# A change to a kernel

A Trainium2 kernel in raw Bass. Each change is traced through the code before it is run; then its result is given, and at the end why.

## The inputs

From the reference program:

~~~python
kernel_name = 'mk_seq_postln_d1_jaxref_r4_1a4246'
~~~

The reference program's inputs, by name, type and shape:

~~~text
L0_attn_hidden_states: float32 [16, 512, 256]
L0_attn_Wq: float32 [256, 256]
L0_attn_Wk: float32 [256, 256]
L0_attn_Wv: float32 [256, 256]
L0_attn_Wb: float32 [4, 256]
L0_attn_qconv_w: float32 [256, 4]
L0_attn_kconv_w: float32 [256, 4]
L0_attn_vconv_w: float32 [256, 4]
L0_attn_fir_short_w: float32 [4, 64, 3]
L0_attn_fir_long_w: float32 [4, 64, 63]
L0_attn_gate_w1: float32 [512, 288]
L0_attn_gate_b1: float32 [512]
L0_attn_gate_w2: float32 [16, 512]
L0_attn_log_temp: float32 [4]
L0_attn_base_bias: float32 [4, 4]
L0_attn_floor_raw: float32 [4, 4]
L0_attn_onorm_w: float32 [64]
L0_attn_Wo: float32 [256, 256]
L0_ffn_router_w: float32 [256, 8]
L0_ffn_router_b: float32 [8]
L0_ffn_we_gate: float32 [8, 256, 256]
L0_ffn_we_up: float32 [8, 256, 256]
L0_ffn_we_down: float32 [8, 256, 256]
~~~

## The kernel

This version passes the check below. Parts that the changes do not touch are left out, as marked.

~~~python
from contextlib import ExitStack
import concourse.bass as bass
from concourse import mybir
F32 = mybir.dt.float32
F32R = mybir.dt.float32r
BF16 = mybir.dt.bfloat16
U32 = mybir.dt.uint32
I32 = mybir.dt.int32
ALU = mybir.AluOpType
ACT = mybir.ActivationFunctionType
AX = mybir.AxisListType
P = 128
BATCH, SEQ, D = 16, 512, 256
HEADS, DH = 4, 64
TOKENS = BATCH * SEQ
TILES = TOKENS // P
TPB = SEQ // P
CH = D // P
# ... lines 19 to 26 left out
def need(eng, sem, value):
    if isinstance(value, int) and value <= 0:
        return
    eng.wait_ge(sem, value)
def hold(eng, sem, value):
    need(eng, sem, value)
    if not isinstance(value, int):
# ... lines 34 to 41 left out
def conv_and_fir(nc, t):
    G = BATCH * CH
    HALF = P // 2
    TB, RV, NF, XB, LAG = 8, 4, 3, 4, 4
    QUAD = OCT // 2
    OCTETS = D // OCT
    with ExitStack() as ctx:
        def sb(name, shape, dt=F32):
            return ctx.enter_context(nc.sbuf_tensor("A_" + name, shape, dt))
# ... lines 51 to 53 left out
        def sem(name):
            sems.append(nc.alloc_semaphore(name="A_" + name))
            return sems[-1]
# ... lines 57 to 65 left out
        work = sb("work", [P, XB * CH * SEQ + 2 * SEQ + 3 * (HALF + SEQ) + 3 * SEQ])
# ... lines 67 to 69 left out
        place = [0]
        def part(n):
            place[0] += n
            return work[:, place[0] - n:place[0]]
        x_t = part(XB * CH * SEQ).rearrange("p (u c n) -> p u c n", u=XB, c=CH)
# ... lines 75 to 83 left out
        x_in = [sem(f"x_in{i}") for i in range(XB)]
# ... lines 85 to 104 left out
        def turned_range(n):
            s, m = n // CH, n % CH
            return slice(m * P, (m + 1) * P), slice(s * TPB, (s + 1) * TPB)
        with nc.Block() as block:
            @block.sync
            def _(sp):
# ... lines 111 to 114 left out
                for s in range(BATCH + LAG):
                    if s < BATCH:
                        need(sp, projected, CH * (s - XB + 1))
                        sp.dma_start(x_t[:, s % XB], xd[:, :, s * SEQ:(s + 1) * SEQ]).then_inc(x_in[s % XB], 16)
                    q = s - LAG
                    if q >= 0:
                        rows = slice(q * TPB, (q + 1) * TPB)
# ... lines 122 to 168 left out
            def _(pe):
                pe.wait_ge(weights_in, 48)
                pe.wait_ge(pool_ok, 3)
                def project(n):
                    s, m = n // CH, n % CH
                    pe.wait_ge(x_in[s % XB], 16 * (s // XB + 1))
                    need(pe, taps, 3 * (n - 1))
                    for c in range(CH):
                        mm = nc.tensor.matmul(ps_x[n % 2][:], wv[:, c, m * P:(m + 1) * P],
                                              x_t[:, s % XB, c, :], start=c == 0, stop=c == CH - 1)
# ... lines 179 to 320 left out
NEXP, TOPK = 8, 2
# ... lines 322 to 330 left out
ROW = D + 8
TOK2, SECOND, LEAN = D, D + 1, D + 2
# ... lines 333 to 339 left out
def delta_and_gate(nc, t, keep):
    with ExitStack() as ctx:
        def sb(name, shape, dt=F32):
            return ctx.enter_context(nc.sbuf_tensor("B_" + name, shape, dt))
        def ps(name, shape=(P, 512)):
            return ctx.enter_context(nc.psum_tensor("B_ps_" + name, list(shape), F32))
        def sem(name):
            return ctx.enter_context(nc.semaphore("B_" + name))
# ... lines 348 to 355 left out
        before = sb("before", [P, P], BF16); ones = sb("ones", [P, P], BF16)
# ... lines 357 to 380 left out
        rl = sb("rl", [P, PT, NEXP]); mx8 = sb("mx8", [P, PT, 8]); mi8 = sb("mi8", [P, PT, 8], U32)
# ... lines 382 to 396 left out
        sl_in = [sem(f"short_long_in{i}") for i in range(2)]; x_in = [sem(f"x_in{i}") for i in range(2)]
# ... lines 398 to 431 left out
        def hp(h):
            return slice((h % 2) * DH, (h % 2 + 1) * DH)
        with nc.Block() as block:
            @block.sync
            def _(sp):
# ... lines 437 to 463 left out
                def load_x1(i):
                    hold(sp, scattered, 16 * PT * TOPK * i)
                    hold(sp, x1_out, 32 * i)
                    for b in range(2):
                        r = bass.ds(i * PT + b * TPB, TPB)
                        sp.dma_start(x1[:, b, :, 0:D], tok("x")[:, r, :]).then_inc(x_in[b], 16)
# ... lines 470 to 479 left out
                def solve_dmas(p):
                    for k in a_kept:
                        hold(sp, k, 4 * (p + 1))
                    for k in range(NBLK):
                        s = slice(k * BLK, (k + 1) * BLK)
# ... lines 485 to 488 left out
                def solved_dmas(p):
# ... lines 490 to 495 left out
                    for k in (1, 3):
                        s = slice(k * BLK, (k + 1) * BLK)
# ... lines 498 to 508 left out
                def step(i, has_prev, has_next, has_after):
                    load_xg(i, 0)
                    if has_prev:
                        store_x1(i - 1)
                    load_xg(i, 1)
                    if has_next:
                        solve_dmas(i + 1)
                    if has_after:
                        load_xa(i + 2)
                    if has_next:
                        solved_dmas(i + 1)
                    if has_next:
                        load_v(i + 1)
                    load_x1(i)
                    if has_next:
                        load_paths(i + 1)
                step(0, False, True, True)
                with sp.Fori(1, PAIRS - 2) as i:
                    step(i, True, True, True)
                step(PAIRS - 2, True, True, False)
                step(PAIRS - 1, True, False, False)
# ... lines 530 to 536 left out
            def _(pool):
# ... lines 538 to 579 left out
                def scatter(i):
                    pool.wait_ge(rt, RT * (i + 1))
                    pool.wait_ge(leaned, i + 1)
                    pool.nop(nofuse=True)
                    dispatch(pool, t, x1, slot_u, scattered)
# ... lines 585 to 590 left out
                def step(i, has_prev, has_next):
                    if has_next:
                        fill_blocks(i + 1)
                    if has_prev:
                        scatter(i - 1)
                    if has_next:
                        mask_at(i + 1)
                step(0, False, True)
                with pool.Fori(1, PAIRS - 1) as i:
                    step(i, True, True)
                step(PAIRS - 1, True, False)
                pool.wait_ge(scattered, 16 * PT * TOPK * (PAIRS - 1))
            @block.tensor
            def _(pe):
# ... lines 605 to 631 left out
                def betas(p):
                    need(pe, beta_ok, 2 * p)
                    need(pe, rn_ok, 2 * p)
                    if not isinstance(p, int) or p > 1:
# ... lines 636 to 648 left out
                def turn_k(p, j):
                    b, m = j // CH, j % CH
                    for q in range(TPB):
                        s = slice((b * TPB + q) * P, (b * TPB + q + 1) * P)
# ... lines 653 to 655 left out
                def a_products(p, jj):
                    for c in range(4):
                        s = slice((2 * jj + c // 2) * P, (2 * jj + c // 2 + 1) * P)
# ... lines 659 to 663 left out
                def at_products(p, jj):
                    for c in range(4):
                        s = slice((2 * jj + c // 2) * P, (2 * jj + c // 2 + 1) * P)
# ... lines 667 to 721 left out
                def merges(i, has_next):
# ... lines 723 to 741 left out
                    for bank, u0 in ((B4, 0), (B5, 16)):
                        for u in range(u0, u0 + 16):
                            for q in range(2):
                                s = slice(q * 64, q * 64 + 32)
# ... lines 746 to 782 left out
                def from_state(i, s):
                    pe.wait_ge(r_s, 6 * i + 2 * s)
                    for c in range(4):
                        b, m = c // 2, c % 2
                        tl = slice((b * TPB + s) * P, (b * TPB + s + 1) * P)
# ... lines 788 to 790 left out
                    for c in range(4):
                        b, m = c // 2, c % 2
                        tl = slice((b * TPB + s) * P, (b * TPB + s + 1) * P)
# ... lines 794 to 919 left out
                def rank(i):
                    pe.wait_ge(rt, RT * i + 7)
                    pe.wait_ge(rn_ok, 2 * min(i + 3, PAIRS) if isinstance(i, int) else 2 * (i + 3))
# ... lines 923 to 943 left out
                def step(i, has_prev, has_next):
                    if has_next:
                        hold(pe, x_out, 16 * (i + 1))
                        project(i + 1, 0)
                    merges(i, has_next)
                    pe.wait_ge(m_dve, 9 * (i + 1))
                    solve_rows(i, 0)
                    pe.wait_ge(m_act, 9 * (i + 1))
                    if has_prev:
                        turn_mix(i - 1)
                    recur(i, has_prev, has_next)
                    if has_next:
                        stage1b(i + 1, i - 1 if has_prev else None)
                    else:
                        router(i - 1)
                        turn_routes(i - 1)
                        rank(i - 1)
                    for b in range(2):
                        gate(i, b, has_prev, has_next)
                    if has_next:
                        at_first(i + 1)
                    for b in range(2):
                        turn_logits(i, b, has_prev, has_next)
                    if has_next:
                        at_rest(i + 1)
                step(0, False, True)
                with pe.Fori(1, PAIRS - 1) as i:
                    step(i, True, True)
                step(PAIRS - 1, True, False)
# ... lines 973 to 982 left out
            def _(act):
# ... lines 984 to 1020 left out
                def keep_routes(i):
                    act.wait_ge(rt_mm, i + 1)
                    act.wait_ge(beta_turned, min(i + 3, PAIRS) if isinstance(i, int) else i + 3)
# ... lines 1024 to 1064 left out
                def merge(i, k):
# ... lines 1066 to 1070 left out
                    if k == 0:
                        for q in range(2):
                            s = slice(q * 64, q * 64 + 32)
                            cp(z1[s, 16:32, :], c(B3[s, :]))
                    elif k == 1:
                        for q in range(2):
                            s = slice(q * 64, q * 64 + 32)
# ... lines 1078 to 1121 left out
                def lean(i):
                    act.wait_ge(rt, RT * i + 5)
                    A(x1[:].rearrange("p b t c -> p (b t) c")[:, :, LEAN], lead[:], ACT.Tanh, scale=0.5).then_inc(leaned, 1)
                def gate(i, b, has_prev):
# ... lines 1126 to 1130 left out
                    for c in range(HID_CH):
                        act.wait_ge(gate_mm, 4 * half + c + 1)
                        A(hid[:, c, :], X[c % 2][:], ACT.Gelu, bias=b1[:, c:c + 1]).then_inc(gelu_ok, 1)
                        if has_prev and b == 0 and c == 1:
                            lean(i - 1)
# ... lines 1136 to 1146 left out
                def load_solved(p):
                    hold(act, x_out, 16 * (p + 1))
                    for k in (0, 2, 1):
                        s = slice(k * BLK, (k + 1) * BLK)
# ... lines 1151 to 1153 left out
                    for k in (0, 2):
                        s = slice(k * BLK, (k + 1) * BLK)
# ... lines 1156 to 1210 left out
                def step(i, has_prev, has_next, has_after):
                    recur(i, has_prev, has_next)
                    if has_next:
                        stage1b(i + 1, i - 1 if has_prev else None)
                    else:
                        keep_routes(i - 1)
                    for b in range(2):
                        gate(i, b, has_prev)
                    if has_next:
                        keep_at(i + 1)
                    merge_and_mix(i, has_next, has_after)
                step(0, False, True, True)
                with act.Fori(1, PAIRS - 2) as i:
                    step(i, True, True, True)
                step(PAIRS - 2, True, True, False)
                step(PAIRS - 1, True, False, False)
# ... lines 1227 to 1232 left out
                lean(PAIRS - 1)
            @block.vector
            def _(dve):
# ... lines 1236 to 1251 left out
                low = slice(2 * STATS, 3 * STATS)
# ... lines 1253 to 1277 left out
                def stage1b(p, last=None, first=False):
# ... lines 1279 to 1291 left out
                    def keep_even(jj):
                        ts = slice(2 * jj, 2 * jj + 2)
# ... lines 1294 to 1311 left out
                    if last is not None:
                        place(last)
# ... lines 1314 to 1329 left out
                def merge(i, k):
# ... lines 1331 to 1335 left out
                    if k == 0:
                        for q in range(2):
                            s = slice(q * 64, q * 64 + 32)
                            cp(z1[s, 0:16, :], c(B2[s, :]))
                    elif k == 1:
                        for q in range(2):
                            s = slice(q * 64, q * 64 + 32)
# ... lines 1343 to 1360 left out
                def recur(i, has_prev, has_next):
# ... lines 1362 to 1373 left out
                    def state(s):
# ... lines 1375 to 1377 left out
                        for q in range(2):
                            hs = slice(q * DH, (q + 1) * DH)
# ... lines 1380 to 1555 left out
                def add_out(i, b):
                    dve.wait_ge(x_in[b], 16 * (i + 1))
# ... lines 1558 to 1607 left out
                def place(i):
                    c = RT * i
                    o4 = oh[:].rearrange("p (t k) e -> p t k e", k=TOPK)
                    dve.wait_ge(ranked, i + 1)
                    V.tensor_tensor(rk[:], SM[:, 2 * P:2 * P + PT * NEXP].rearrange("p (t e) -> p t e", e=NEXP),
                                    base8[:].unsqueeze(1).to_broadcast([P, PT, NEXP]), ALU.add).then_inc(rt, 1)
                    dve.wait_ge(rt, c + 8)
                    V.tensor_tensor(o4, o4, rk[:].unsqueeze(2).to_broadcast([P, PT, TOPK, NEXP]), ALU.mult).then_inc(rt, 1)
                    dve.wait_ge(rt, c + 9)
                    V.tensor_reduce(slot_f[:], oh[:], AX.X, ALU.add).then_inc(rt, 1)
                    dve.wait_ge(rt, c + 10)
                    dve.nop(nofuse=True)
                    V.tensor_copy(slot_u[:], slot_f[:]).then_inc(rt, 1)
                    V.tensor_reduce(m_sum[:], m_bf[:].rearrange("p t e -> p e t"), AX.X, ALU.add).then_inc(rt, 1)
                    dve.wait_ge(rt, c + 12)
                    V.tensor_tensor(m_acc[:], m_acc[:], m_sum[:], ALU.add).then_inc(rt, 1)
                for g in range(5):
                    taps_of(0, g)
                stage1b(0, first=True)
                solver(0)
                taps_of(1, 0)
                first_rows(0)
                for k in range(5):
                    merge(0, k)
                def step(i, has_prev, has_next, has_after):
                    recur(i, has_prev, has_next)
                    if has_next:
                        stage1b(i + 1, i - 1 if has_prev else None)
                        solver(i + 1)
                    else:
                        choose(i - 1)
                        stats(i)
                        place(i - 1)
                    merge_and_mix(i, has_next, has_after)
                step(0, False, True, True)
                with dve.Fori(1, PAIRS - 2) as i:
                    step(i, True, True, True)
                step(PAIRS - 2, True, True, False)
                step(PAIRS - 1, True, False, False)
                end = PAIRS - 1
                for b in range(2):
                    add_out(end, b)
                    row_stats(end, b)
                scale_norm(end)
                choose(end)
                place(end)
EXTRA = NEXP
NMOE = TOKENS * TOPK // P + EXTRA
SPARE = NEXP * CAP
GU = 2 * D
def experts_and_combine(nc, t, keep):
    with ExitStack() as ctx:
        def sb(name, shape, dt=F32):
            return ctx.enter_context(nc.sbuf_tensor("C_" + name, shape, dt))
        def ps(name):
            return ctx.enter_context(nc.psum_tensor("C_ps_" + name, [P, 512], F32))
        def sem(name):
            return ctx.enter_context(nc.semaphore("C_" + name))
        m_acc = keep["m_acc"]
        def parts(name, shape):
            return [sb(f"{name}_{x}", shape, F32R) for x in ("high", "low")]
        wide, narrow = NEXP * CH * GU, NEXP * CH * D
        w_parts = parts("w", [P, wide + narrow])
        wgu = [w[:, 0:wide].rearrange("p (e c n) -> p e c n", e=NEXP, c=CH) for w in w_parts]
        wd = [w[:, wide:].rearrange("p (e c n) -> p e c n", e=NEXP, c=CH) for w in w_parts]
        PRODUCTS = ((0, 0), (0, 1), (1, 0))
        WP = 6
        ident = sb("ident", [P, P]); ones = sb("ones", [P, P], BF16); zero = sb("zero", [P, NEXP + EXTRA, ROW]); inowhere = sb("inowhere", [P, NEXP + EXTRA], I32)
        i8 = sb("i8", [P, NEXP], I32); it = sb("it", [P, NMOE], I32); i64 = sb("i64", [P, TILES], I32)
        ip = sb("ip", [P, 1], I32)
        f8 = sb("f8", [P, NEXP]); ft = sb("ft", [P, NMOE]); f64 = sb("f64", [P, TILES]); fp = sb("fp", [P, 1])
        cnt = sb("cnt", [P, NEXP]); gt = sb("gt", [P, NEXP, TILES]); tiles = sb("tiles", [P, NEXP])
        below = sb("below", [P, NEXP, NEXP]); tbase = sb("tbase", [P, NEXP]); tend = sb("tend", [P, NEXP])
# ... lines 1681 to 1689 stand in the diff
        YB = 10
        FRONT = 12
        spent = [w[:].bitcast(F32) for w in w_parts]
        per_part = (wide + narrow) // (G4 * TOPK * D)
        def gx(g):
            if g < FRONT:
                flat = keep["area"][:, g * G4 * D:(g + 1) * G4 * D]
            else:
                at = (YB - per_part) * G4 * TOPK * D + (g - FRONT) * G4 * D
                flat = spent[1][:, at:at + G4 * D]
            return flat.rearrange("p (t c) -> p t c", t=G4)
        def gy(g):
            part, at = divmod(g % YB, per_part)
            return spent[part][:, at * G4 * TOPK * D:(at + 1) * G4 * TOPK * D].rearrange("p (t c) -> p t c", t=G4)
        lbn = sb("lbn", [P, 2, G4, 6]); mv = sb("mv", [P, 2, G4, 2]); rstd = sb("rstd", [P, 2, G4]); shift = sb("shift", [P, 2, G4])
        eps = sb("eps", [P, 1])
        ps_x = [ps(f"x{i}") for i in range(2)]; ps_g = [ps(f"g{i}") for i in range(2)]
        ps_a = [ps(f"a{i}") for i in range(2)]; ps_y = [ps(f"y{i}") for i in range(2)]
        w_in, pool_c, idx, counted = keep["experts_in"], sem("pool_const"), sem("tables"), sem("counted")
        tiles_ok, pads_ok, dest_ok = sem("tiles_ok"), sem("pads_ok"), sem("dest_ok")
        zero_ok, normed, rest = sem("zero_ok"), sem("normed"), sem("last_rows")
        zeroed, spare_ok = sem("pads_zeroed"), sem("spare_zeroed")
        x_in = [sem(f"x_in{i}") for i in range(XB)]; w_high, w_low, x_low, a_low = sem("w_high"), sem("w_low"), sem("x_low"), sem("a_low")
        y_out = [sem(f"y_out{i}") for i in range(2)]
        x_turned, x_kept, gu_mm, silu_ok, act_ok = (sem(n) for n in ("x_turned", "x_kept", "gu_mm", "silu_ok", "act_ok"))
        a_turned, a_kept, y_mm, y_kept = (sem(n) for n in ("a_turned", "a_kept", "y_mm", "y_kept"))
        gy_in = [sem(f"gy_in{i}") for i in range(YB)]; front_in, gx_in = sem("front_in"), [sem(f"gx_in{i}") for i in range(groups - FRONT)]
        fin, rooted, scaled = sem("final_dve"), sem("final_rooted"), sem("final_scaled")
        out_ok = sem("out")
        FIN = 2 + 2 * G4
        PL = 4
        xs = t["xs_d"]
        ytok = t["y_d"][0:TOPK * TOKENS].rearrange("(t p k) c -> p t (k c)", p=P, k=TOPK)
        tok = lambda n: t[n].rearrange("(t p) c -> p t c", p=P)
        with nc.Block() as block:
            @block.sync
            def _(sp):
                sp.wait_ge(zero_ok, 4)
                for k in range(EXTRA):
                    sp.dma_start(xs[SPARE + k * P:SPARE + (k + 1) * P, :], zero[:, NEXP + k]).then_inc(spare_ok, 16)
                sp.wait_ge(pads_ok, 1)
                for e in range(NEXP):
                    row = sp.value_load(pad_i[0:1, e:e + 1], min_val=0, max_val=NEXP * CAP - P)
                    sp.dma_start(xs[bass.ds(row, P), :], zero[:, e]).then_inc(zeroed, 16)
                sp.wait_ge(rest, 16 * PT * TOPK)
                sp.wait_ge(tiles_ok, 2)
                sp.wait_ge(zeroed, 16 * NEXP)
                sp.wait_ge(spare_ok, 16 * EXTRA)
                def load(j, q):
                    hold(sp, x_turned, j - XB + 1)
                    hold(sp, placed, PL // 2 * (j - XB) + PL - q % 2 * PL // 2)
                    row = sp.value_load(xrow_i[0:1, bass.ds(j, 1)], min_val=0, max_val=SPARE + (EXTRA - 1) * P)
                    sp.dma_start(xb[:, q], xs[bass.ds(row, P), :]).then_inc(x_in[q], 16)
                for q in range(XB):
                    load(q, q)
                with sp.Fori(1, NMOE // XB) as i:
                    for q in range(XB):
                        load(XB * i + q, q)
                def load_y(g):
                    if g >= YB:
                        sp.wait_ge(fin, FIN * (g - YB) + 2)
                    sp.dma_start(gy(g), ytok[:, g * G4:(g + 1) * G4, :]).then_inc(gy_in[g % YB], 16)
                for u in range(2):
                    sp.wait_ge(y_out[u], 16 * NMOE // 2)
                for g in range(YB):
                    load_y(g)
                for g in range(FRONT, groups):
                    sp.dma_start(gx(g), tok("x1_d")[:, g * G4:(g + 1) * G4, :]).then_inc(gx_in[g - FRONT], 16)
                for g in range(YB, groups):
                    load_y(g)
            @block.gpsimd
            def _(pool):
                pool.iota(i8[:], [[1, NEXP]], base=0, channel_multiplier=0).then_inc(pool_c, 1)
                pool.iota(it[:], [[1, NMOE]], base=0, channel_multiplier=0).then_inc(pool_c, 1)
                pool.iota(i64[:], [[P, TILES]], base=0, channel_multiplier=0).then_inc(pool_c, 1)
                pool.iota(ip[:], [[0, 1]], base=0, channel_multiplier=1).then_inc(pool_c, 1)
                pool.iota(inowhere[:], [[P, NEXP + EXTRA]], base=TOPK * TOKENS, channel_multiplier=1).then_inc(pool_c, 1)
                dispatch(pool, t, keep["x1"], keep["slot_u"], rest)
                pool.memset(ident[:], 0.0).then_inc(pool_c, 1)
                pool.wait_ge(pool_c, 6)
                pool.affine_select(out=ident[:], in_=ident[:], compare_op=ALU.not_equal, fill=1.0, base=0,
                                   pattern=[[-1, P]], channel_multiplier=1).then_inc(pool_c, 1)
                def scatter(j, u, q):
                    hold(pool, dest_ok, j + 1)
                    hold(pool, y_kept, j + 1)
                    pool.indirect_dma_start(t["y_d"][:, :], bass.IndirectOffsetOnAxis(ap=dest[:, q:q + 1], axis=0),
                                            yb[:, u], None).then_inc(y_out[u], 16)
                with pool.Fori(0, NMOE // 4) as i:
                    for q in range(4):
                        scatter(4 * i + q, q % 2, q)
                for u in range(2):
                    pool.wait_ge(y_out[u], 16 * NMOE // 2)
            @block.tensor
            def _(pe):
                mm = nc.tensor.matmul
                pe.wait_ge(zero_ok, 1)
                mm(ps_y[0][:, 0:NEXP], ones[:], m_acc[:], start=True, stop=True).then_inc(counted, 1)
                pe.wait_ge(w_low, WP)
                pe.wait_ge(pool_c, 7)
                pe.wait_ge(tiles_ok, 2)
                def turn_x(j, q):
                    u = q % 2
                    pe.wait_ge(x_in[q], 16 // XB * (j - q) + 16)
                    need(pe, x_low, j - 1)
                    for c in range(CH):
                        w = nc.tensor.transpose(ps_x[u][:, c * P:(c + 1) * P], xb[:, q, c * P:(c + 1) * P], ident[:])
                    w.then_inc(x_turned, 1)
                def experts(j):
                    both = pe.value_load(ex_i[0:1, bass.ds(j, 1)], min_val=0, max_val=NEXP * NEXP - 1)
                    return both % NEXP, both // NEXP
                def products(out, left, right, u, e, done):
                    n_ = 0
                    for c in range(CH):
                        for lp, rp in PRODUCTS:
                            w = mm(out, left[lp][:, u, c, :], right[rp][:, bass.ds(e, 1), c, :], start=n_ == 0,
                                   stop=n_ == CH * len(PRODUCTS) - 1)
                            n_ += 1
                    w.then_inc(done, 1)
                def gate_up(j, u, e):
                    pe.wait_ge(x_low, j + 1)
                    need(pe, act_ok, j - 1)
                    products(ps_g[u][:], xt, wgu, u, e, gu_mm)
                def turn_act(j, u):
                    pe.wait_ge(act_ok, j + 1)
                    need(pe, a_low, j - 1)
                    for c in range(CH):
                        w = nc.tensor.transpose(ps_a[u][:, c * P:(c + 1) * P], av[:, u, c * P:(c + 1) * P], ident[:])
                    w.then_inc(a_turned, 1)
                def down(j, u, e):
                    pe.wait_ge(a_low, j + 1)
                    need(pe, y_kept, j - 1)
                    products(ps_y[u][:, 0:D], avt, wd, u, e, y_mm)
                turn_x(0, 0)
                turn_x(1, 1)
                gate_up(0, 0, experts(0)[0])
                def step(j, q):
                    u = q % 2
                    e, e_down = experts(j)
                    if not isinstance(j, int) or j > 2:
                        down(j - 3, 1 - u, e_down)
                    if not isinstance(j, int) or j + 1 < NMOE:
                        turn_x(j + 1, (q + 1) % XB)
                    if not isinstance(j, int) or j > 1:
                        turn_act(j - 2, u)
                    gate_up(j, u, e)
                for j in range(1, 3 + XB):
                    step(j, j % XB)
                with pe.Fori(1, NMOE // XB - 1) as i:
                    for k in range(XB):
                        step(XB * i + 3 + k, (3 + k) % XB)
                for j in range(NMOE - XB + 3, NMOE):
                    step(j, j % XB)
                for j in range(NMOE - 3, NMOE):
                    if j > NMOE - 3:
                        turn_act(j, j % 2)
                    down(j, j % 2, experts(j)[0])
            @block.scalar
            def _(act):
                A = nc.scalar.activation
                act.wait_ge(w_in, 16 * 3 * NEXP)
                for k in range(WP):
                    piece = slice(k * (wide + narrow) // WP, (k + 1) * (wide + narrow) // WP)
                    A(w_parts[0][:, piece], keep["area"][:, piece], ACT.Copy).then_inc(w_high, 1)
                def keep_x(j, u):
                    act.wait_ge(x_turned, j + 1)
                    need(act, gu_mm, j - 1)
                    A(xt[0][:, u].rearrange("p c n -> p (c n)"), ps_x[u][:, 0:D], ACT.Copy).then_inc(x_kept, 1)
                def keep_a(j, u):
                    act.wait_ge(a_turned, j + 1)
                    need(act, y_mm, j - 1)
                    A(avt[0][:, u].rearrange("p c n -> p (c n)"), ps_a[u][:, 0:D], ACT.Copy).then_inc(a_kept, 1)
                def silu(j, u):
                    act.wait_ge(gu_mm, j + 1)
                    need(act, act_ok, j - 1)
                    A(sg[:, u], ps_g[u][:, 0:D], ACT.Silu).then_inc(silu_ok, 1)
                def keep_y(j, u, q):
                    act.wait_ge(y_mm, j + 1)
                    if not isinstance(j, int) or j > 1:
                        act.wait_ge(y_out[u], 8 * (j - u))
                    act.wait_ge(placed, PL // 2 * (j - q % 2) + PL)
                    A(yb[:, u], ps_y[u][:, 0:D], ACT.Copy, scale=share[:, q:q + 1]).then_inc(y_kept, 1)
                def step(j, q):
                    u = q % 2
                    if not isinstance(j, int) or j + 1 < NMOE:
                        keep_x(j + 1, 1 - u)
                    if not isinstance(j, int) or j > 1:
# ... lines 1876 to 1900 stand in the diff
                def norm(g):
                    act.wait_ge(scaled, 2 * (g + 1))
                    for j in range(G4):
                        w = A(gx(g)[:, j], gx(g)[:, j], ACT.Identity, bias=shift[:, g % 2, j:j + 1],
                              scale=rstd[:, g % 2, j:j + 1])
                    w.then_inc(normed, 1)
                def store(g):
                    act.wait_ge(normed, g + 1)
                    act.dma_start(tok("out")[:, g * G4:(g + 1) * G4, :], gx(g)).then_inc(out_ok, 16)
                for g in range(groups):
                    root(g)
                    if g:
                        norm(g - 1)
                        store(g - 1)
                norm(groups - 1)
                store(groups - 1)
                act.wait_ge(out_ok, 16 * groups)
            @block.vector
            def _(dve):
                V = nc.vector
                count = [0]
                def then(ins):
                    ins.then_inc(idx, 1)
                    count[0] += 1
                    dve.wait_ge(idx, count[0])
                V.memset(ones[:], 1.0).then_inc(zero_ok, 1)
                V.memset(zero[:], 0.0).then_inc(zero_ok, 1)
                dve.wait_ge(pool_c, 5)
                bc = lambda x, d, shape: x.unsqueeze(d).to_broadcast(shape)
                V.memset(eps[:], 1e-5).then_inc(idx, 1)
                V.tensor_copy(f8[:], i8[:]).then_inc(idx, 1)
                V.tensor_copy(ft[:], it[:]).then_inc(idx, 1)
                V.tensor_copy(f64[:], i64[:]).then_inc(idx, 1)
                V.tensor_copy(fp[:], ip[:]).then_inc(idx, 1)
                count[0] = 5
                dve.wait_ge(zero_ok, 2)
                V.tensor_copy(zero[:, :, TOK2], inowhere[:]).then_inc(zero_ok, 1)
                V.memset(zero[:, :, SECOND:SECOND + 1], -1.0).then_inc(zero_ok, 1)
                dve.wait_ge(counted, 1)
                then(V.tensor_copy(cnt[:], ps_y[0][:, 0:NEXP]))
                then(V.scalar_tensor_tensor(pad[:], f8[:], float(CAP), cnt[:], ALU.mult, ALU.add))
                V.tensor_copy(pad_i[:], pad[:]).then_inc(pads_ok, 1)
                s = [P, NEXP, TILES]
                then(V.tensor_tensor(gt[:], bc(cnt[:], 2, s), bc(f64[:], 1, s), ALU.is_gt))
                then(V.tensor_reduce(tiles[:], gt[:], AX.X, ALU.add))
                s = [P, NEXP, NEXP]
                then(V.tensor_tensor(below[:], bc(f8[:], 2, s), bc(f8[:], 1, s), ALU.is_gt))
                then(V.tensor_tensor(below[:], below[:], bc(tiles[:], 1, s), ALU.mult))
                then(V.tensor_reduce(tbase[:], below[:], AX.X, ALU.add))
                then(V.tensor_tensor(tend[:], tbase[:], tiles[:], ALU.add))
                s = [P, NMOE, NEXP]
                then(V.tensor_tensor(ge[:], bc(ft[:], 2, s), bc(tend[:], 1, s), ALU.is_ge))
                then(V.tensor_reduce(ex[:], ge[:], AX.X, ALU.add))
                then(V.tensor_scalar(exc[:], ex[:], float(NEXP - 1), None, ALU.min))
                then(V.tensor_copy(exb[:, 0:3], exc[:, 0:3]))
                then(V.scalar_tensor_tensor(exb[:, 3:NMOE], exc[:, 0:NMOE - 3], float(NEXP), exc[:, 3:NMOE], ALU.mult, ALU.add))
                V.tensor_copy(ex_i[:], exb[:]).then_inc(tiles_ok, 1)
                then(V.tensor_tensor(ge[:], ge[:], bc(tiles[:], 1, s), ALU.mult))
                then(V.tensor_reduce(tb[:], ge[:], AX.X, ALU.add))
                then(V.tensor_tensor(tb[:], ft[:], tb[:], ALU.subtract))
                then(V.tensor_scalar(xrow[:], ex[:], float(CAP), None, ALU.mult))
                V.scalar_tensor_tensor(xrow_i[:], tb[:], float(P), xrow[:], ALU.mult, ALU.add).then_inc(tiles_ok, 1)
                def gated(j, u):
                    dve.wait_ge(silu_ok, j + 1)
                    need(dve, a_turned, j - 1)
                    V.tensor_tensor(av[:, u], sg[:, u], ps_g[u][:, D:GU], ALU.mult).then_inc(act_ok, 1)
                def low_x(j, u):
                    dve.wait_ge(x_kept, j + 1)
                    need(dve, gu_mm, j - 1)
                    flat = lambda x: x[:, u].rearrange("p c n -> p (c n)")
                    V.tensor_tensor(flat(xt[1]), ps_x[u][:, 0:D], flat(xt[0]), ALU.subtract).then_inc(x_low, 1)
                def low_a(j, u):
                    dve.wait_ge(a_kept, j + 1)
                    need(dve, y_mm, j - 1)
# ... lines 1975 to 1987 stand in the diff
                    dve.wait_ge(placed, n + 2)
                    V.tensor_tensor(dest[:, two], other[:, two], xb[:, q:q + 2, TOK2], ALU.add).then_inc(dest_ok, 2)
                    V.tensor_tensor(other[:, two], other[:, two], lean, ALU.mult).then_inc(placed, 1)
                    dve.wait_ge(placed, n + 3)
                    V.tensor_tensor(share[:, two], even[:, two], other[:, two], ALU.add).then_inc(placed, 1)
                for k in range(WP):
                    piece = slice(k * (wide + narrow) // WP, (k + 1) * (wide + narrow) // WP)
                    dve.wait_ge(w_high, k + 1)
                    V.tensor_tensor(w_parts[1][:, piece], keep["area"][:, piece], w_parts[0][:, piece],
                                    ALU.subtract).then_inc(w_low, 1)
# ... lines 1998 to 2003 stand in the diff
                    if not isinstance(j, int) or j > 1:
# ... lines 2005 to 2011 stand in the diff
                    for k in range(XB):
# ... lines 2013 to 2019 stand in the diff
                    c, u = FIN * g, g % 2
                    if g < FRONT:
                        dve.wait_ge(front_in, 16 * FRONT)
                    else:
                        dve.wait_ge(gx_in[g - FRONT], 16)
                    dve.wait_ge(gy_in[g % YB], 16 * (g // YB + 1))
                    for k in range(TOPK):
                        if k:
                            dve.wait_ge(fin, c + 1)
                        V.tensor_tensor(gx(g), gx(g), gy(g)[:, :, k * D:(k + 1) * D], ALU.add).then_inc(fin, 1)
                    dve.wait_ge(fin, c + 2)
                    for j in range(G4):
                        V.bn_stats(lbn[:, u, j], gx(g)[:, j]).then_inc(fin, 1)
                    need(dve, normed, g - 1)
                    for j in range(G4):
                        dve.wait_ge(fin, c + 2 + j + 1)
                        V.bn_aggr(mv[:, u, j], lbn[:, u, j]).then_inc(fin, 1)
                def combined(g):
                    u = g % 2
                    dve.wait_ge(rooted, g + 1)
                    V.reciprocal(rstd[:, u], rstd[:, u]).then_inc(scaled, 1)
                    dve.wait_ge(scaled, 2 * g + 1)
                    V.scalar_tensor_tensor(shift[:, u], mv[:, u, :, 0], -1.0, rstd[:, u], ALU.mult, ALU.mult).then_inc(scaled, 1)
                for g in range(groups):
                    combine(g)
                    if g:
                        combined(g - 1)
                combined(groups - 1)
def post_norm_layer(nc, t):
    t = dict(t)
    for name, shape in (
        ("v_d", (TOKENS, D)), ("short_d", (TOKENS, D)), ("long_d", (HEADS, P // 2, 2 * TILES * DH)), ("x1_d", (TOKENS, D)),
        ("scr_a", (NBLK, BLK, UNITS, BLK)), ("scr_x", (P, BLK, BLK)), ("scr_xt", (P, BLK, BLK)),
        ("xs_d", (SPARE + EXTRA * P, ROW)), ("y_d", (TOPK * TOKENS + (NEXP + EXTRA) * P, D)),
    ):
        t[name] = nc.dram_tensor(name, shape, F32, kind="Internal").ap()
    conv_and_fir(nc, t)
    with ExitStack() as ctx:
        def sb(name, shape, dt=F32):
            return ctx.enter_context(nc.sbuf_tensor(name, shape, dt))
        area = sb("area", [P, 3 * UNITS * P])
        wgu = area[:, 0:NEXP * CH * GU].rearrange("p (e c n) -> p e c n", e=NEXP, c=CH)
        wd = area[:, NEXP * CH * GU:NEXP * CH * (GU + D)].rearrange("p (e c n) -> p e c n", e=NEXP, c=CH)
        keep = {
            "area": area, "wgu": wgu, "wg": wgu[:, :, :, 0:D], "wu": wgu[:, :, :, D:GU], "wd": wd,
            "experts_in": ctx.enter_context(nc.semaphore("experts_in")),
            "x1": sb("x1", [P, 2, TPB, ROW]), "slot_u": sb("slot_u", [P, PT * TOPK], U32),
            "m_acc": sb("m_acc", [P, NEXP], BF16),
        }
        delta_and_gate(nc, t, keep)
        experts_and_combine(nc, t, keep)
def kernel(**inputs):
    import numpy as np
    import concourse.bacc as bacc
    from concourse.bass_utils import run_bass_kernel_spmd
    def arr(name):
        return np.asarray(inputs[name])
    def turned(name):
        return np.ascontiguousarray(arr(name).T)
    def lanes(w):
        return np.pad(w, ((0, 0), (0, LANE - w.shape[1])))
    x = np.ascontiguousarray(arr("L0_attn_hidden_states").reshape(TOKENS, D))
    fir_long = np.zeros((D, FPAD), x.dtype)
    fir_long[:, P // 2 + 1:P // 2 + 1 + FIR] = arr("L0_attn_fir_long_w").reshape(D, FIR)
    fir_long = np.ascontiguousarray(fir_long.reshape(2, D // OCT, OCT // 2, FPAD).transpose(1, 3, 0, 2))
    arrays = {
        "x": x, "xT": np.ascontiguousarray(x.T),
        "WqT": turned("L0_attn_Wq"), "WkT": turned("L0_attn_Wk"), "WvT": turned("L0_attn_Wv"),
# ... lines 2088 to 2105 left out
~~~

## The check

Each version is built for the chip and then run in the instruction-level simulator with its race detector on. The run must end, and the outputs must be finite and agree with the reference within bounds. A version can fail by a data race, a semaphore race, a deadlock, NaN or inf, wrong values, a read of memory that it has not written, or a refusal by the build. The simulator fills memory that was never written with NaN and refuses most reads of bytes that still belong to an earlier tile. The race detector takes semaphore waits and drains, with what follows from them, as order. Queue order serves between TensorE's matmuls and transposes, except in the row-tile case below; on another engine it does not order a compute instruction's write after an earlier compute instruction's read, whatever the distance. It also counts as data races, when nothing orders them, two engines on one PSUM bank and 32-partition quadrant, reads included; two matmuls from different row tiles of one tiling mode into one bank and quadrant; and two Pool instructions in which different Q7 cores both read or both write the same 16 partitions, the cores being counted from each operand's start partition. A wait on an engine's compute instruction covers its earlier compute instructions. Most reads of SBUF or PSUM bytes last written under another tensor's name are refused, padding included.

## Change 1, to the kernel above

~~~diff
--- before.py
+++ after.py
@@ -1681,9 +1681,9 @@
         ge = sb("ge", [P, NMOE, NEXP]); ex = sb("ex", [P, NMOE]); tb = sb("tb", [P, NMOE])
         xrow = sb("xrow", [P, NMOE]); xrow_i = sb("xrow_i", [P, NMOE], I32); ex_i = sb("ex_i", [P, NMOE], I32); exc = sb("exc", [P, NMOE]); exb = sb("exb", [P, NMOE])
         pad = sb("pad", [P, NEXP]); pad_i = sb("pad_i", [P, NEXP], I32)
-        share = sb("share", [P, 4]); even = sb("even", [P, 4]); other = sb("other", [P, 4])
         XB = 8
-        xb = sb("xb", [P, XB, ROW]); dest = sb("dest", [P, 4], U32); placed = sem("placed"); xt = parts("xt", [P, 2, CH, P]); sg = sb("sg", [P, 2, D]); av = sb("av", [P, 2, D])
+        share = sb("share", [P, XB]); even = sb("even", [P, XB]); other = sb("other", [P, XB])
+        xb = sb("xb", [P, XB, ROW]); dest = sb("dest", [P, XB], U32); placed = sem("placed"); xt = parts("xt", [P, 2, CH, P]); sg = sb("sg", [P, 2, D]); av = sb("av", [P, 2, D])
         avt = parts("avt", [P, 2, CH, P]); yb = sb("yb", [P, 2, D])
         G4 = 4
         groups = TILES // G4
@@ -1876,25 +1876,27 @@
                         keep_a(j - 2, u)
                     silu(j, u)
                     if not isinstance(j, int) or j > 1:
-                        keep_y(j - 2, u, (q + 2) % 4)
+                        keep_y(j - 2, u, (q + XB - 2) % XB)
                 keep_x(0, 0)
                 keep_x(1, 1)
                 silu(0, 0)
                 for j in range(1, 4):
-                    step(j, j % 4)
+                    step(j, j)
                 act.wait_ge(w_low, WP)
                 for g in range(FRONT):
                     act.dma_start(gx(g), tok("x1_d")[:, g * G4:(g + 1) * G4, :]).then_inc(front_in, 16)
-                    step(2 * g + 4, 2 * g % 4)
-                    step(2 * g + 5, (2 * g + 1) % 4)
-                with act.Fori(FRONT // 2 + 1, NMOE // 4 - 1) as i:
-                    for q in range(4):
-                        step(4 * i + q, q)
-                for j in range(NMOE - 4, NMOE):
-                    step(j, j % 4)
+                    for j in (2 * g + 4, 2 * g + 5):
+                        step(j, j % XB)
+                for j in range(2 * FRONT + 4, 4 * XB):
+                    step(j, j % XB)
+                with act.Fori(4, NMOE // XB - 1) as i:
+                    for q in range(XB):
+                        step(XB * i + q, q)
+                for j in range(NMOE - XB, NMOE):
+                    step(j, j % XB)
                 for j in (NMOE - 2, NMOE - 1):
                     keep_a(j, j % 2)
-                    keep_y(j, j % 2, j % 4)
+                    keep_y(j, j % 2, j % XB)
                 def root(g):
                     act.wait_ge(fin, FIN * (g + 1))
                     A(rstd[:, g % 2], mv[:, g % 2, :, 1], ACT.Sqrt, bias=eps[:, 0:1]).then_inc(rooted, 1)
@@ -1975,13 +1977,12 @@
                     flat = lambda x: x[:, u].rearrange("p c n -> p (c n)")
                     V.tensor_tensor(flat(avt[1]), ps_a[u][:, 0:D], flat(avt[0]), ALU.subtract).then_inc(a_low, 1)
                 def place(j, q):
-                    d = q % 4
-                    dve.wait_ge(x_in[q], 16 // XB * (j - q) + 16)
-                    dve.wait_ge(x_in[q + 1], 16 // XB * (j - q) + 16)
-                    if not isinstance(j, int) or j > 3:
+                    for k in range(2):
+                        dve.wait_ge(x_in[q + k], 16 // XB * (j - q) + 16)
+                    if not isinstance(j, int) or j >= XB:
                         for u in range(2):
-                            dve.wait_ge(y_out[u], 8 * (j - d % 2) - 16)
-                    two, lean = slice(d, d + 2), xb[:, q:q + 2, LEAN]
+                            dve.wait_ge(y_out[u], 8 * (j - q % 2) + 16 - 8 * XB)
+                    two, lean = slice(q, q + 2), xb[:, q:q + 2, LEAN]
                     n = j // 2 * PL if isinstance(j, int) else j * (PL // 2)
                     V.tensor_tensor(other[:, two], xb[:, q:q + 2, SECOND], ex[:, bass.ds(j, 2)], ALU.is_equal).then_inc(placed, 1)
                     V.tensor_scalar(even[:, two], lean, -0.5, 0.5, ALU.mult, ALU.add).then_inc(placed, 1)
@@ -1998,6 +1999,7 @@
                 low_x(0, 0)
                 low_x(1, 1)
                 gated(0, 0)
+                place(0, 0)
                 def step(j, k):
                     if not isinstance(j, int) or j + 1 < NMOE:
                         low_x(j + 1, (k + 1) % 2)
@@ -2005,7 +2007,7 @@
                         low_a(j - 2, k % 2)
                     gated(j, k % 2)
                     if k % 2 == 0:
-                        place(j - 2, (k + XB - 2) % XB)
+                        place(j, k)
                 for j in range(1, 3 + XB):
                     step(j, j % XB)
                 with dve.Fori(1, NMOE // XB - 1) as i:
@@ -2013,7 +2015,6 @@
                         step(XB * i + 3 + k, (3 + k) % XB)
                 for j in range(NMOE - XB + 3, NMOE):
                     step(j, j % XB)
-                place(NMOE - 2, XB - 2)
                 for j in (NMOE - 2, NMOE - 1):
                     low_a(j, j % 2)
                 def combine(g):
~~~

### Trace

**Step 1. The diff, in order.**
- Hunk 1: `share`, `even`, `other` and `dest` grow from 4 columns to `XB` = 8; `XB` is defined first.
- Hunk 2: the ScalarE steps use a slot modulo 8, `keep_y` gets `(q + XB - 2) % XB`, and the loop becomes a prefix, `Fori(4, NMOE // XB - 1)` and a tail.
- Hunk 3: `place` writes columns q and q+1, and its `y_out` wait becomes `8 * (j - q % 2) + 16 - 8 * XB` for j >= 8.
- Hunk 4: `place(0, 0)` is added after `gated(0, 0)`.
- Hunk 5: a VectorE step calls `place(j, k)` in place of `place(j - 2, ...)`.
- Hunk 6: the trailing `place(NMOE - 2, XB - 2)` goes.

**Step 2. Space and shapes.** Four tensors grow by 4 columns of 4 bytes, 64 bytes per partition in all, before padding. The slice `q:q+2` with q in {0, 2, 4, 6} ends at 8 at most. The operands keep their dtypes and engines. Nothing is wrong in the sizes.

**Step 3. ScalarE loop coverage.** `NMOE` = 8192·2/128 + 8 = 136. Steps 1..3 come first, then g = 0..11 gives 4..27, then `range(28, 32)`, then i = 4..15 gives 32..127, then 128..135. Each tile occurs once. `keep_y(j-2)` at j = 2 has q = 0, at j = 8 has q = 6, and at j = 33 (q = 1) has q = 7. The last two calls use 134 % 8 = 6 and 135 % 8 = 7. The `share` column equals the tile modulo 8 throughout, which matches the columns that `place` writes.

**Step 4. VectorE loop coverage.** Steps 1..10, then i = 1..15 gives 11..130, then 131..135. Even steps call `place(2)`, ..., `place(134)`, and `place(0, 0)` stands before them. That is 68 calls, each with 4 increments of `placed` and 2 of `dest_ok`, so 272 and 136. The removed tail call is covered by step 134.

**Step 5. Can the earlier placement deadlock?** `place(8)` waits on `x_in[0]` and `x_in[1]` at 2·8+16 = 32. The second load of those slots holds on `placed`: for j = 8, 2·0+4 = 4; for j = 9, 2·1+4−2 = 4. `place(0)` supplies 4. The holds on `x_turned` are 1 and 2, met early by TensorE. `place(8)` also waits on both `y_out` at 8·8+16−64 = 16, that is scatters 0 and 1. Scatter 1 needs `y_kept` 2, given by `keep_y(1)` in ScalarE step 3. TensorE supplies `down(1)` in step 4, and its inputs from VectorE are `low_a(1)` in VectorE step 3. All of this precedes VectorE step 8. At the last call, `place(134)`, the wait is 8·134+16−64 = 1024 = 64 scatters per parity, through tile 127. It needs only tiles eight behind. No cycle is found.

**Step 6. Is `share` safe under that wait?** `place(8)` writes `share[:, 0:2]`. Its readers are `keep_y(0)` and `keep_y(1)`. `scatter(0)` holds on `y_kept` 1 and `scatter(1)` on `y_kept` 2, and `place(8)` waits for both completions at `y_out` 16. That closes the reuse. The intermediate columns `even` and `other` are handled by VectorE with waits on `placed`.

**Step 7. Who reads `dest`?** The Pool reader is
`bass.IndirectOffsetOnAxis(ap=dest[:, q:q + 1], axis=0)`,
called from
`with pool.Fori(0, NMOE // 4) as i:` / `for q in range(4): scatter(4 * i + q, q % 2, q)`.
No hunk touches it. Pool therefore reads columns 0..3 only:
- tiles 0..3: columns 0..3, written by `place(0)` and `place(2)`, correct;
- tile 4: `scatter(4, 0, 0)` reads column 0, while `place(4)` wrote its destinations to columns 4 and 5;
- tiles 5, 6, 7: columns 1, 2, 3, likewise not theirs;
- tile 8: column 0, its own.
So half of the tiles are scattered to another tile's rows. `dest_ok` counts still release Pool, so it does not hang. The column holds written, in-range indices, so no unwritten read follows.

**Step 8. Is the column-0 read of `scatter(4)` ordered against its next writer?** The next writer of `dest[:, 0:2]` is `place(8)`. Its direct `y_out` waits are 16 on each parity, which cover scatters 0 and 1. `scatter(4)` would bring `y_out[0]` to 48. Question: does another chain order them?
- `gated(8)` precedes `place(8)` and waits `silu_ok` 9. ScalarE's `silu(8)` follows `keep_y(5)`, issued in its step 7. The ScalarE waits by then are `y_out[0]` 8·4 = 32 from `keep_y(4)` and `y_out[1]` 8·4 = 32 from `keep_y(5)`. These cover scatters 0..3.
- `keep_y(6)`, the first to wait for `y_out[0]` 48, is issued after `silu(8)` in the same step, so it is not behind `gated(8)`.
- `low_a(6)` waits `a_kept` 7, from `keep_a(6)`, also before `keep_y(6)`.
- TensorE waits for `y_kept`, which comes from ScalarE, not for `y_out`.
- The sync queue's loads hold on `x_turned` and `placed` only.
No printed wait places `scatter(4)`, not even its issue, before the write in `place(8)`. In the other direction, `scatter(4)` waits `dest_ok` 5 and `y_kept` 5. `dest_ok` 5 is met by `place(4)`, which gives 6, so the read does not wait for `place(8)`, which would give 10. The pair is unordered: VectorE writes column 0 against the DMA's index read of it. `scatter(5)` and column 1 form a second pair.

**Step 9. The remaining semaphores.** `y_out[0]` is shared by scatters 0, 2, 4. `scatter(2)` follows `keep_y(2)`, which waited for `y_out[0]` 16, so two scatters of one parity are never in flight together; a partial count cannot pass the wait. This matters, since the Trainium skill's "DMA: Bandwidth & Descriptors" warns that two in-flight DMAs on one semaphore can fill each other's count. No semaphore race follows.

**Step 10. Weighing.** Two consequences share one cause: the Pool scatter keeps a period of four columns while `place` has a period of eight. The unordered pair at `place(8)` and `scatter(4)` exists on every schedule, since it rests on missing order and not on timing, and it is met early in the tile loop. The misplaced rows would give wrong values, seen only when outputs are compared. The race detector is expected to report the conflict on `dest` first.

Verdict before the run: it fails with a data race (chance of passing: 2 in 100).

### Result

The version failed with a data race.

~~~text
RaceCondition: Single-core race (core 0)
WRITE(C_dest) without proper synchronization with prior op READ(C_dest) that updates C_y_out0 to 48, but this WRITE only waited on C_y_out0 >= 32.
Prior Instruction I-9885 :  PL DMACopy out=[dt.float32@y_d_set:[[256, 18432], [1, 256]]] in=[dt.float32@C_yb_set:[[512, 128], [1, 256]], dt.uint32@C_dest_set:[[8, 128], [1, 1]], R[Pool_last_index_9883]] queue=qPoolDynamic mode=Copy oob_is_err=True cce_op=AluOpType.bypass single_packet=False ant_dge_precooked=False  update:S[C_y_out0]+=16
Current Instruction I-12738 : DVE TensorTensor out=[dt.uint32@C_dest_set:[[8, 128], [1, 2]]] in=[dt.float32@C_other_set:[[8, 128], [1, 2]], dt.float32@C_xb_set+256:[[2112, 128], [264, 2]]] op=AluOpType.add  update:S[C_dest_ok]+=2
~~~

## Trying a fix

Steps 7 and 8 found this fault. I-9885 is `scatter(4, 0, 0)`, raising `C_y_out0` to 48; I-12738 on `C_dest` is a `place` write that waited only for 32, so likely `place(10)` in columns 2 and 3, beyond the `place(8)` example. Pool needs period `XB`.

~~~diff
--- before.py
+++ after.py
@@ -1775,7 +1775,7 @@
                     pool.indirect_dma_start(t["y_d"][:, :], bass.IndirectOffsetOnAxis(ap=dest[:, q:q + 1], axis=0),
                                             yb[:, u], None).then_inc(y_out[u], 16)
-                with pool.Fori(0, NMOE // 4) as i:
-                    for q in range(4):
-                        scatter(4 * i + q, q % 2, q)
+                with pool.Fori(0, NMOE // XB) as i:
+                    for q in range(XB):
+                        scatter(XB * i + q, q % 2, q)
                 for u in range(2):
                     pool.wait_ge(y_out[u], 16 * NMOE // 2)
~~~

Pool now reads `dest` at the tile number modulo 8, where `place` writes it. `place(j)` waits for the scatters of tiles j-8 and j-7, exactly the last readers of its two columns, in `dest` and through `y_kept` in `share`. 136 tiles make 17 full rounds, so both `y_out` totals and all holds stay. The remaining risk is a second ordering fault hidden in the earlier placement or in left-out lines; none is seen in the printed waits. Chance of passing: 90 in 100.

The patched version passed the check.

The run confirms that Pool's period of `XB` with `place` cures the data race; the patched version was not run on a chip. It adds no wait and gives up no part of the change. The try's "likely `place(10)` in columns 2 and 3" is false: `C_dest` is written at offset 0 and `C_xb` read at +256, slot 0's `TOK2`, so it is `place(8)`; `place(10)` would read at +784.

## Why change 1 failed

The rule, from the check's text and the message, is that a write on one engine must be ordered after an earlier read by another queue, by a wait or a drain or by what follows from them. Before the change both sides had a period of four, and `8 * (j - d % 2) - 16` made `place(8)` wait for 48 on `y_out[0]`, which covered `scatter(4)`.

A chip would be harmed too: by the code, tiles 4 to 7 of every eight take another tile's destination rows, whatever the timing (not run on a chip).

The trace in hindsight. The forecast was right. Step 7 decided it by setting the untouched Pool loop of four columns against the new columns of `place`, and step 8 named the unordered pair, with the right count of 32. Two remarks beside the main line go too far. Step 7 says that "no unwritten read follows", which holds for `dest` only: the rows of `y_d` that belong to tiles 4 to 7 of every eight get no scatter in the printed code, and `load_y` reads `y_d` later. For the same reason step 10's "seen only when outputs are compared" is not supported, since those rows could first show as NaN or as a read of unwritten memory. The column 1 pair with `scatter(5)` is not in the message, and the misplaced rows were not reported either. The patched version has neither, since every tile there reads the column that `place` wrote for it.

To carry over. When a change alters the slot period of a table or relaxes its writer's reuse wait, list every reader of the table on every engine, including loops the diff leaves alone. Check that each reads the slot that was written for it, and that the next write of that slot is ordered after the read.
